# A change to a kernel

A Trainium2 kernel in raw Bass. Each change is traced through the code before it is run; then its result is given, and at the end why.

## The inputs

From the reference program:

~~~python
kernel_name = 'mk_prb_d1_jaxref_r8_e60e9e'
~~~

The reference program's inputs, by name, type and shape:

~~~text
L0_attn_x: float32 [4, 512, 256]
L0_attn_Wq: float32 [2048, 256]
L0_attn_Wk: float32 [2048, 256]
L0_attn_Wv: float32 [2048, 256]
L0_attn_Wa: float32 [2048, 256]
L0_attn_ba: float32 [2048]
L0_attn_Wb: float32 [16, 256]
L0_attn_bb: float32 [16]
L0_attn_conv_q_w: float32 [2048, 1, 4]
L0_attn_conv_q_b: float32 [2048]
L0_attn_conv_k_w: float32 [2048, 1, 4]
L0_attn_conv_k_b: float32 [2048]
L0_attn_conv_v_w: float32 [2048, 1, 4]
L0_attn_conv_v_b: float32 [2048]
L0_attn_Wg: float32 [2048, 256]
L0_attn_ln_g: float32 [128]
L0_attn_ln_b: float32 [128]
L0_attn_Wo: float32 [256, 2048]
L0_ffn_W_router: float32 [256, 8]
L0_ffn_W_gate: float32 [256, 688]
L0_ffn_W_up: float32 [256, 688]
L0_ffn_W_down: float32 [688, 256]
L0_ffn_sA_gate: float32 [256, 8]
L0_ffn_sB_gate: float32 [8, 688]
L0_ffn_sA_up: float32 [256, 8]
L0_ffn_sB_up: float32 [8, 688]
L0_ffn_sA_down: float32 [688, 8]
L0_ffn_sB_down: float32 [8, 256]
L0_ffn_A_gate: float32 [8, 256, 8]
L0_ffn_B_gate: float32 [8, 8, 688]
L0_ffn_A_up: float32 [8, 256, 8]
L0_ffn_B_up: float32 [8, 8, 688]
L0_ffn_A_down: float32 [8, 688, 8]
L0_ffn_B_down: float32 [8, 8, 256]
L0_ffn_expert_bias: float32 [8]
~~~

## The kernel

This version passes the check below. Parts that the changes do not touch are left out, as marked.

~~~python
from contextlib import ExitStack
import concourse.bass as bass
from concourse import mybir
F32 = mybir.dt.float32
ALU = mybir.AluOpType
ACT = mybir.ActivationFunctionType
AX = mybir.AxisListType
B, T, D, H, DH = 4, 512, 256, 16, 128
NP = B * H
NT = B * T
KC = 4
HALO = KC - 1
E, R, DFF = 8, 8, 688
LR = E * R + R
NF = (DFF + 127) // 128
# ... lines 16 to 21 stand in the diff
BL = 4
NB = C // BL
NS = T // C
BP = BL * NP
CW0, CB0 = 0, 3 * KC * H
BA0 = CB0 + 3 * H
BB0 = BA0 + H
# ... lines 29 to 35 left out
PC = B * PT_
# ... lines 37 to 65 left out
def slot_pairs(s):
    u, b = divmod(s, 2)
    return 2 * (u % 2) + b, 4 * (u // 2)
def build(nc, x_tm, wqT, wkT, wvT, waT, wgT, woT, small, w_gate, w_up, w_down, a_gate, b_gate,
# ... lines 70 to 72 left out
    base_d = dram("base_d", (NT, D))
    xnT_d = dram("xnT_d", (128, 2 * B * (HALO + T)))
# ... lines 75 to 83 left out
    with ExitStack() as ctx:
        def sb(name, shape):
            return ctx.enter_context(nc.sbuf_tensor(name, shape, F32))
        def sem(name):
            return ctx.enter_context(nc.semaphore(name))
        SM = sb("SM", [128, NSMALL])
        ident = sb("ident", [128, 128])
        ones = sb("ones", [128, 128])
        mask = {4: sb("mask4", [128, 8]), 8: sb("mask8", [128, 4]), 16: sb("mask16", [128, 2])}
        eps = sb("eps", [128, 4])
        BAH = sb("BAH", [128, H])
        NARENA = 52512
        arena = sb("arena", [128, NARENA])
        CW = SM[:, CW0:CW0 + 3 * KC * H].rearrange("p (x i h) -> p x i h", x=3, i=KC)
# ... lines 98 to 100 left out
        LNG, LNB = SM[:, LN0:LN0 + 1], SM[:, LN0 + 1:LN0 + 2]
# ... lines 102 to 104 left out
        pos = [0]
        XNT_AT = NARENA - 2 * B * (HALO + T)
        def take(n):
            pos[0] += n
            assert pos[0] <= NARENA
            return arena[:, pos[0] - n:pos[0]]
        XNTf = arena[:, XNT_AT:NARENA]
        XNT = XNTf.rearrange("p (k b n) -> p k b n", k=2, b=B)
        W4 = take(4 * 2 * H * DH).rearrange("p (x c n) -> p x c n", x=4, c=2)
        after_w4 = pos[0]
        KQSTf, KBST, VSTf = take(PSC * 2 * C * NP), take(PSC * C * NP), take(PSC * C * NP)
        ASTf, SFSTf, EST = take(PSC * C * NP), take(PSC * C * NP), take(PSC * 7 * NP)
        KQST = KQSTf.rearrange("k (l p e t) -> k p l e t", p=NP, e=2, t=BL)
        VST = VSTf.rearrange("v (l p t) -> v p l t", p=NP, t=BL)
        AST = ASTf.rearrange("v (l p t) -> v p l t", p=NP, t=BL)
        ACC_AT = pos[0]
        ACC = take(NACC * 4 * PC).rearrange("p (s h b n) -> p s h b n", s=NACC, h=4, b=B)
        assert pos[0] <= XNT_AT
        pos[0] = 0
        S = take(NP * DH).rearrange("v (p k) -> v p k", p=NP)
        Xf = [take(2 * C * NP)]
        PT32 = take(16 * DH).rearrange("r (g v) -> r g v", g=16)
        KBT = take(16 * DH).rearrange("r (g k) -> r g k", g=16)
        assert pos[0] <= after_w4
        KQ1 = take(2 * C * NP)
        KB = [take(C * NP).rearrange("k (p t) -> k p t", p=NP) for _ in range(2)]
        VAS = take(4 * 3 * BP).rearrange("v (s r p t) -> v s r p t", s=4, r=3, t=BL)
# ... lines 132 to 136 left out
        OT = take(BP).rearrange("v (p t) -> v p t", t=BL)
        assert pos[0] >= ACC_AT
        PTL = take(8 * DH)
        GL = {n: take(512) for n in (4, 8, 16)}
        G0 = take(2 * 512).rearrange("r (w x) -> r w x", w=2)
        STR = take(2 * 4 * DH).rearrange("k (s g v) -> k s g v", s=2, g=4)
        TMP = take(6 * NP).rearrange("v (p x) -> v p x", x=6)
        XG = take(2 * CH).rearrange("p (k n) -> p k n", k=2)
        WGA = take(2 * 2 * DH).rearrange("p (c n) -> p c n", c=2)
        assert pos[0] <= XNT_AT, (pos[0], XNT_AT)
        WGB = G2[:, 0:2 * 2 * DH].rearrange("p (c n) -> p c n", c=2)
        GST = [STR[:, 0].rearrange("k g v -> k (g v)"), STR[:, 1].rearrange("k g v -> k (g v)"), G0[:, 1], G0[:, 0]]
        KQf = [XNTf[:, 0:2 * C * NP], KQ1]
        KQ = [x.rearrange("k (l p e t) -> k l p e t", p=NP, e=2, t=BL) for x in KQf]
        X = [x.rearrange("v (l p e t) -> v l p e t", p=NP, e=2, t=BL) for x in Xf]
        pos[0] = 0
        WGT = take(2 * H * DH).rearrange("p (c n) -> p c n", c=2)
        GATEf = [take(H * CH)]
# ... lines 155 to 168 stand in the diff
        XIN = take(NX * D).rearrange("p (n d) -> p n d", n=NX)
        XNf = take(NX * D)
        XN = XNf.rearrange("p (n d) -> p n d", n=NX)
        GT = XNf[:, 0:NX * 64].rearrange("p (n a b) -> p n a b", n=NX, a=E)
        EQ = XNf[:, 1024:1024 + NX * 64].rearrange("p (n a b) -> p n a b", n=NX, a=E)
        WEXP = XNf[:, 2048:2048 + NX * LR].rearrange("p (n l) -> p n l", n=NX)
        HID = XNf[:, 0:NF * CH].rearrange("p (f t) -> p f t", f=NF)
        WG = take(2 * DFF).rearrange("p (c f) -> p c f", c=2)
        WU = take(2 * DFF).rearrange("p (c f) -> p c f", c=2)
        WD = take(NF * D).rearrange("p (f d) -> p f d", f=NF)
# ... lines 179 to 183 left out
        BD = take(D)
        WT = take(NT)
        XAf = take(2 * CH)
        XAG, XAU = XAf[:, 0:CH], XAf[:, CH:2 * CH]
        SG = take(2 * CH).rearrange("p (s t) -> p s t", s=2)
        SQ = [x.rearrange("p (n d) -> p n d", n=4) for x in (SG.rearrange("p s t -> p (s t)"), XAf)]
        HAD = take(CH)
        BASE = take(2 * D).rearrange("p (s d) -> p s d", s=2)
# ... lines 192 to 196 left out
        BT = take(NT)[0:H, :]
        assert pos[0] <= XNT_AT
        PS = ctx.enter_context(nc.psum_tensor("PS", [128, 8 * 512], F32))
        def bank(i, n=512, k=1):
            return PS[:, 512 * i:512 * i + n * k]
        ld_x = [sem(f"ld_x{c}") for c in range(4)]
        ld_small, ld_ffn, ld_attn = sem("ld_small"), sem("ld_ffn"), sem("ld_attn")
        consts, masks = sem("consts"), sem("masks")
# ... lines 205 to 228 left out
        zeros, g_stored = sem("zeros"), [sem(f"g_stored{i}") for i in range(2)]
        up_psum, s_updated, s_scaled = sem("up_psum"), sem("s_updated"), sem("s_scaled")
        tr_psum, tr_ready, rd_psum, x_read = sem("tr_psum"), sem("tr_ready"), sem("rd_psum"), sem("x_read")
        r_stored, kc_ready = sem("r_stored"), sem("kc_ready")
        pa_full, pa_done, pd_full, pd_done = sem("pa_full"), sem("pa_done"), sem("pd_full"), sem("pd_done")
        p_head, p_ready, p_ext = sem("p_head"), sem("p_ready"), sem("p_ext")
        pt_psum, pt_ready = sem("pt_psum"), sem("pt_ready")
# ... lines 236 to 248 stand in the diff
        def silu_of(x):
            pp = slice(16 * (x % 4), 16 * (x % 4) + 16)
            dst = VST[:, pp] if x >= 2 * NQ // 3 else KQST[:, pp, :, 1 - x // 4, :]
            return dst, ACC[:, x % NACC].rearrange("p h b (l t) -> p (h b) l t", t=BL)
        def items_of(m, nxt):
            return [x for x in PREP_AT[m] if nxt or x in IN_LAST]
        def a_item(n, x, nxt):
# ... lines 256 to 260 left out
        def chunks(engine, chunk):
            with engine.Fori(0, NS // 4 - 1) as i:
                for q in range(4):
                    chunk(i * 4 + q, i * 2 + q // 2, q % 2, True, True, (i, q))
            for c in range(2):
                chunk(NS - 4 + c, NS // 2 - 2, c, True, True, None)
            chunk(NS - 2, NS // 2 - 1, 0, True, False, None)
            chunk(NS - 1, NS // 2 - 1, 1, False, False, None)
        @block.sync
        def _(sp):
# ... lines 271 to 284 left out
            assert n_ffn == 11
# ... lines 286 to 291 left out
            for b in range(B):
                sp.wait_ge(beta_ready, 2 * b + 2)
                sp.dma_start(beta_d.rearrange("c (s h b t) -> h b (c s) t", s=PSC, h=H, b=B)[:, b],
                             BT[:, T * b:T * (b + 1)].rearrange("h (n t) -> h n t", t=C)).then_inc(beta_stored, 16)
            with sp.Fori(0, NCH) as c:
                for q in range(4):
                    sp.wait_ge(base_ready, c * 4 + q + 1)
                    sp.dma_start(base_d[bass.ds(c * CH + 128 * q, 128), :], BASE[:, q % 2, :]).then_inc(base_stored[q % 2], 16)
            for stored in base_stored:
                sp.wait_ge(stored, 16 * NX // 2 + 16)
            sp.wait_ge(beta_stored, 16 * B)
# ... lines 303 to 340 left out
            def store_products(w, item):
                sp.wait_ge(pa_done, item)
                for s in range(4):
                    rows = r_d[w:w + 1, 520 * s:520 * s + 32 * 2072].rearrange("o (r x) -> (o r) x", x=2072)[:, 0:512]
                    sp.dma_start(rows, G0[s:128:4, w]).then_inc(r_stored, 16)
# ... lines 346 to 358 left out
            def load_xg(col):
                sp.dma_start(XG.rearrange("p k (b n) -> p k b n", b=B), xn_v[:, :, :, bass.ds(col, 128)]).then_inc(xg_in, 16)
            def load_wga(q):
                sp.dma_start(WGA, wg_v[:, :, DH * 4 * q:DH * (4 * q + 2)]).then_inc(wga_in, 16)
# ... lines 363 to 366 left out
            def chunk(n, i, c, nxt, nxt2, early):
                if early:
                    it, q = early
                    sp.wait_ge(corr_full, n * 9 + 2)
                    sp.dma_start(WGB, wg_v[:, :, DH * (4 * q + 2):DH * (4 * q + 4)]).then_inc(wgb_in, 16)
                    for k in range(4):
                        sp.wait_ge(early_gate, n * 4 + k + 1)
                        lo = CH * (4 * q + k)
                        sp.dma_start(gate_d[bass.ds(it, 1), :, lo:lo + CH].rearrange("c v x -> (c v) x"), GST[k]).then_inc(early_stored[k], 16)
                        if k == 1:
                            load_wga((q + 1) % 4)
                    if q == 3:
                        load_xg(it * -128 + (128 * (NCH - 2) + HALO))
                if not nxt:
                    sp.wait_ge(x_read, 1 + n * 16)
                    sp.dma_start(WGT, wgT.rearrange("(c p) n -> p c n", p=128)).then_inc(ld_last, 16)
                    sp.wait_ge(corr_full, n * 9 + 2)
                    sp.dma_start(WO, woT.rearrange("(h p) d -> p h d", p=128)).then_inc(ld_wo, 16)
                for m in range(NB):
# ... lines 386 to 403 left out
                    elif nxt:
# ... lines 405 to 409 left out
                    elif m == 3 and nxt:
# ... lines 411 to 421 left out
            for s in range(4):
                sp.wait_ge(o_stored[s], 32 * NS)
            sp.wait_ge(p_ready, NB * NS)
            sp.wait_ge(p_ext, 7 * (NS - 1) + 4)
            sp.wait_ge(xg_in, 16 * (NCH - 1) + 16)
            sp.wait_ge(wga_in, 16 * (NS - 4) + 16)
            def load_base(c):
                sp.dma_start(BASEC[:, c % 2], base_d.rearrange("(b c t) d -> c t b d", b=B, c=NCH)[c]).then_inc(base_in[c % 2], 16)
# ... lines 430 to 443 stand in the diff
                    sp.dma_start(out[c * 128 + T * q:c * 128 + T * q + 128, :], BASEC[:, c % 2, q, :]).then_inc(out_stored, 16)
                if c + 2 < NCH:
                    sp.wait_ge(out_stored, c * 64 + 64)
                    load_base(c + 2)
            sp.wait_ge(out_stored, NCH * 64)
        @block.gpsimd
        def _(pool):
            tt = nc.gpsimd.tensor_tensor
            pool.dma_start(SM[:, :], small).then_inc(ld_small, 16)
            nc.gpsimd.memset(ident[:, :], 0.0).then_inc(consts, 1)
            nc.gpsimd.memset(tri[:, :, :], 1.0).then_inc(consts, 1)
# ... lines 455 to 461 stand in the diff
                                    base=0, pattern=[[-1, 128]], channel_multiplier=1).then_inc(consts, 1)
            nc.gpsimd.affine_select(out=tri[:, :, :], in_=tri[:, :, :], compare_op=ALU.is_gt, fill=0.0,
                                    base=0, pattern=[[1, E], [-1, E]], channel_multiplier=0).then_inc(consts, 1)
            pool.wait_ge(ld_small, 16)
            tt(BAH[:, :], BA, eps[:, 2:3].to_broadcast([128, H]), ALU.mult).then_inc(half_bias, 1)
            KBS = KBST.rearrange("k (s p l t) -> k s p l t", s=PSC, p=NP, t=BL)
            A4 = ASTf.rearrange("v (l h p t) -> v h l p t", h=2, p=NP // 2, t=BL)
            S4 = SFSTf.rearrange("v (l h p t) -> v h l p t", h=2, p=NP // 2, t=BL)
            blk = SFSTf.rearrange("v (s l o p t) -> v s l o p t", s=PSC, o=2, p=NP, t=BL)[:, :, :, :, :, 3]
            ES = EST.rearrange("v (s r p) -> v s r p", s=PSC, r=7)
            with pool.Fori(0, NPC) as c:
                def suffixes(hf):
# ... lines 474 to 478 left out
                    tt(sf[..., 1], a[..., 2], a[..., 3], ALU.mult).then_inc(sf_step, 1)
                    nc.gpsimd.tensor_copy(sf[..., 2], a[..., 3]).then_inc(sf_step, 1)
                    pool.wait_ge(sf_step, k + 2)
                    tt(sf[..., 0], a[..., 1], sf[..., 1], ALU.mult).then_inc(sf_step, 1)
                    pool.wait_ge(sf_step, k + 3)
                    tt(sf[..., 3], a[..., 0], sf[..., 0], ALU.mult).then_inc(sf_step, 1)
                for x in range(NQ):
                    if NQ // 3 <= x < 2 * NQ // 3:
# ... lines 487 to 489 left out
                        pp = slice(16 * (x - NQ // 3), 16 * (x - NQ // 3) + 16)
                        for s in range(PSC):
                            kb = KBS[:, s, pp]
                            tt(kb, KQST[:, pp, NB * s:NB * (s + 1), 0, :], kb, ALU.mult).then_inc(kb_step, 1)
# ... lines 494 to 498 left out
                for s in range(PSC):
                    tt(ES[:, s, 0:4], blk[:, s, :, 0], blk[:, s, :, 1], ALU.mult).then_inc(sf_step, 1)
                pool.wait_ge(sf_step, c * NSF + 10)
                for s in range(PSC):
                    e8 = ES[:, s, 0:4].rearrange("v (i o) p -> v i o p", o=2)
                    tt(ES[:, s, 4:6], e8[:, :, 0], e8[:, :, 1], ALU.mult).then_inc(sf_step, 1)
                pool.wait_ge(sf_step, c * NSF + 12)
                for s in range(PSC):
                    tt(ES[:, s, 6], ES[:, s, 4], ES[:, s, 5], ALU.mult).then_inc(sf_step, 1)
# ... lines 508 to 513 left out
            def chunk(n, i, c, nxt, nxt2, early):
                d = 1 - c
                Xc = X[c]
                def outputs(m):
# ... lines 518 to 520 left out
                    tt(OT, Xc[:, m, :, 0, :], own, ALU.mult).then_inc(o_step, 1)
                    ov = VAS[:, m % 4, 1]
                    tt(ov, VAS[:, m % 4, 0], Xc[:, m, :, 1, :], ALU.mult).then_inc(o_step, 1)
# ... lines 524 to 526 left out
                    tt(ov, OT, ov, ALU.subtract).then_inc(o_step, 1)
# ... lines 528 to 536 left out
        def _(act):
            act.wait_ge(consts, 7)
# ... lines 539 to 545 left out
            def deviation(c):
                act.wait_ge(ln_var, c + 1)
                nc.scalar.activation(ST8[:, 2, 4 * c:4 * c + 4], ST8[:, 1, 4 * c:4 * c + 4], ACT.Sqrt,
                                     bias=eps[:, 0:1], scale=1.0 / D).then_inc(ln_std, 1)
# ... lines 550 to 567 left out
            for b in range(B):
                bt = BT[:, T * b:T * (b + 1)]
                act.wait_ge(beta_psum, b + 1)
                nc.scalar.activation(bt, bank((5 + b) % 8)[0:H, :], ACT.Sigmoid, bias=BB).then_inc(beta_ready, 1)
                act.wait_ge(beta_ready, 2 * b + 1)
                nc.scalar.mul(bt, bt, 1.0 / DH).then_inc(beta_ready, 1)
            for i in range(4):
                act.wait_ge(wT_psum, i + 1)
                nc.scalar.copy(WT[0:LR, CH * i:CH * (i + 1)], bank(1 + i)[0:LR, :]).then_inc(wT_ready, 1)
# ... lines 577 to 584 left out
            act.wait_ge(beta_stored, 16 * B)
# ... lines 586 to 591 left out
            with act.Fori(0, NPC) as c:
                def last_tap(x, h):
# ... lines 594 to 597 left out
                    nc.scalar.activation(ACC[:, x % NACC, h], raw[:, :, HALO:HALO + PT_], ACT.Identity, bias=CB[:, w, hh:hh + 1],
                                         scale=CW[:, w, KC - 1, hh:hh + 1]).then_inc(job_acc, 1)
# ... lines 600 to 609 left out
                def decays(q):
                    act.wait_ge(a_free, c * (H // 2) + 2 + 2 * q + 2)
                    nc.scalar.activation(AST[:, 16 * q:16 * q + 16], AST[:, 16 * q:16 * q + 16], ACT.Identity, bias=eps[:, 2:3], scale=0.5).then_inc(a_ready, 1)
# ... lines 613 to 670 left out
            for s in range(4):
                rows = r_d[0:1, 520 * s:520 * s + 32 * 2072].rearrange("o (r x) -> (o r) x", x=2072)[:, 0:512]
                act.dma_start(rows, G0[s:128:4, 0]).then_inc(r_stored, 16)
# ... lines 674 to 695 left out
            def gate_sigmoid(q, count):
                act.wait_ge(gate_raw, count)
                g = GATE[0][:, 4 * q:4 * q + 4, :]
                nc.scalar.activation(g, g, ACT.Sigmoid).then_inc(gate_ready, 1)
            def chunk(n, i, c, nxt, nxt2, early):
# ... lines 701 to 730 left out
                for m in range(NB):
# ... lines 732 to 771 left out
                    for h in ([] if nxt else GATE_AT[m]):
                        if h == 0:
                            act.wait_ge(o_ready, n * NB)
                        act.wait_ge(gate_psum, h + 1)
                        nc.scalar.copy(GATE[0][:, h, :], bank(4 + h % 4)).then_inc(gate_raw, 1)
                        if h % 4 == 3:
                            gate_sigmoid(h // 4, h + 1)
# ... lines 779 to 794 stand in the diff
            def mean(c):
                cs = slice(4 * c, 4 * c + 4)
                dve.wait_ge(ld_x[c], 16)
                nc.vector.tensor_reduce(ST8[:, 0, cs], XIN[:, cs, :], AX.X, ALU.add).then_inc(ln_sum, 1)
                dve.wait_ge(ln_sum, c + 1)
                nc.vector.tensor_scalar(ST8[:, 3, cs], ST8[:, 0, cs], -1.0 / D, None, ALU.mult).then_inc(ln_mean, 1)
            def variance(c):
                dve.wait_ge(ln_sq, c + 1)
                nc.vector.tensor_reduce(ST8[:, 1, 4 * c:4 * c + 4], SQ[c % 2], AX.X, ALU.add).then_inc(ln_var, 1)
            def normalise(c):
                cs = slice(4 * c, 4 * c + 4)
# ... lines 806 to 808 left out
                for n in range(4 * c, 4 * c + 4):
                    ins = nc.vector.tensor_scalar(XN[:, n, :], XIN[:, n, :], ST8[:, 3, n:n + 1], ST8[:, 4, n:n + 1], ALU.add, ALU.mult)
# ... lines 811 to 820 left out
            dve.wait_ge(consts, 9)
            for L in (4, 8, 16):
                nc.vector.tensor_reduce(mask[L][:, :], ident[:, :].rearrange("r (j p t) -> r p j t", j=4, t=L), AX.XY, ALU.add).then_inc(masks, 1)
# ... lines 824 to 830 left out
            link(tt(BI[:, :, :], SC[:, :, :], EB.unsqueeze(1).to_broadcast([128, NX, E]), ALU.add))
# ... lines 832 to 834 left out
            link(tt(GT, other, own, ALU.is_gt))
            link(tt(EQ, other, own, ALU.is_equal))
            link(tt(EQ, EQ, tri[:, :, :].unsqueeze(1).to_broadcast([128, NX, E, E]), ALU.mult))
            link(tt(GT, GT, EQ, ALU.add))
            link(nc.vector.tensor_reduce(RK[:, :, :], GT, AX.X, ALU.add))
            link(nc.vector.tensor_scalar(RK[:, :, :], RK[:, :, :], 1.5, None, ALU.is_lt))
            link(tt(RK[:, :, :], RK[:, :, :], SC[:, :, :], ALU.mult))
            link(nc.vector.tensor_reduce(ST8[:, 5, :], RK[:, :, :], AX.X, ALU.add))
            link(nc.vector.tensor_scalar(ST8[:, 5, :], ST8[:, 5, :], 1e-8, None, ALU.add))
            link(nc.vector.reciprocal(ST8[:, 6, :], ST8[:, 5, :]))
            link(nc.vector.tensor_scalar(ST8[:, 6, :], ST8[:, 6, :], 1.0 / R, None, ALU.mult))
            link(tt(RK[:, :, :], RK[:, :, :], ST8[:, 6, :].unsqueeze(2).to_broadcast([128, NX, E]), ALU.mult))
# ... lines 847 to 852 left out
            with dve.Fori(0, NCH) as c:
                wt = WT[0:LR, bass.ds(c * CH, CH)]
                for k, dst in enumerate((XAG, XAU)):
                    dve.wait_ge(xa_psum, c * 2 + k + 1)
                    tt(dst[0:LR, :], bank(4 + k)[0:LR, :], wt, ALU.mult).then_inc(xa_ready, 1)
                for f in range(NF):
                    fr = slice(0, FT[f])
                    dve.wait_ge(gu_sig, c * NF + f + 1)
                    tt(SG[fr, f % 2, :], SG[fr, f % 2, :], bank(2 * (f % 2))[fr, :], ALU.mult).then_inc(gu_silu, 1)
                    dve.wait_ge(gu_silu, c * NF + f + 1)
                    tt(HID[fr, f, :], SG[fr, f % 2, :], bank(2 * (f % 2) + 1)[fr, :], ALU.mult).then_inc(hid_ready, 1)
                dve.wait_ge(had_psum, c + 1)
                tt(HAD[0:LR, :], bank(5)[0:LR, :], wt, ALU.mult).then_inc(had_ready, 1)
                for q in range(4):
                    dve.wait_ge(ffn_psum, c * 4 + q + 1)
                    dve.wait_ge(base_stored[q % 2], c * 32 + 16 * (q // 2) + 16)
                    tt(BASE[:, q % 2, :], bank(6 + q % 2, D), XIN[:, bass.ds(c * 4 + q, 1), :].rearrange("p a d -> p (a d)"), ALU.add).then_inc(base_ready, 1)
            for _ in range(QB):
                nc.vector.nop().then_inc(job_free, 1)
            with dve.Fori(0, NPC) as c:
                for x in range(NQ):
                    w = x * 3 // NQ
                    for pair in range(2):
                        for i in range(TAPS):
                            for h in (2 * pair, 2 * pair + 1):
# ... lines 878 to 885 left out
                                nc.vector.scalar_tensor_tensor(acc, raw[:, :, i:i + PT_], CW[:, w, i, hh:hh + 1], acc,
                                                               ALU.mult, ALU.add).then_inc(job_free if i == TAPS - 1 else tap_add, 1)
            def key_mask(dst, bk, L, count):
                dve.wait_ge(pd_full, count)
                w, size = 32 // L, dst.shape[1]
                rows = size // (8 * w)
                tt(dst.rearrange("r (a p x) -> r a p x", p=w, x=8), bank(bk, size).rearrange("r (a p x) -> r a p x", p=w, x=8),
                   mask[L][:, :].unsqueeze(1).unsqueeze(3).to_broadcast([128, rows, w, 8]), ALU.mult).then_inc(pd_done, 1)
# ... lines 894 to 905 left out
            def chunk(n, i, c, nxt, nxt2, early):
                Xc = X[c]
                def head_sub(b, hf):
# ... lines 909 to 911 left out
                    if b == 0:
                        dve.wait_ge(v_add, n * NB * BL + 1)
                    tt(dst, dst, src, ALU.subtract).then_inc(corr_sub, 1)
                def level_sub(m, k):
# ... lines 916 to 920 left out
                    if k == 0:
                        dve.wait_ge(v_add, (n * NB + m + 1) * BL + 1)
                    tt(dst, dst, src, ALU.subtract).then_inc(corr_sub, 1)
                def state_add(s):
# ... lines 925 to 927 left out
                    tt(dst, dst, bank(4 + s % 2).rearrange("v (g k) -> v g k", g=4), ALU.subtract).then_inc(s_updated, 1)
                def extend(dst, src, factor, L, count):
                    if count:
                        dve.wait_ge(p_ext, n * 7 + count)
                    tt(dst, src, factor.unsqueeze(2).to_broadcast([128, NP, L]), ALU.mult).then_inc(p_ext, 1)
                def far_decay(lo, hi, factor):
                    xs = Xc[:, lo:hi].rearrange("v l p e t -> v l p (e t)")
                    tt(xs, xs, factor.unsqueeze(1).unsqueeze(3).to_broadcast([128, hi - lo, NP, 2 * BL]), ALU.mult).then_inc(nested, 1)
                for m in range(NB):
# ... lines 937 to 942 left out
                    def add(t):
# ... lines 944 to 951 left out
                        tt(W[:, :, t], V[:, :, t], W[:, :, t], ALU.add).then_inc(v_add, 1)
                    def dec(t):
# ... lines 954 to 958 left out
                        tt(xs, xs, A[:, :, t].unsqueeze(2).unsqueeze(3).to_broadcast([128, NP, 2, 3 - t]), ALU.mult).then_inc(x_dec, 1)
                    def weigh(t):
# ... lines 961 to 965 left out
                        tt(TMP[:, :, 0:6 - 2 * t].rearrange("v p (e t) -> v p e t", e=2), GB[:, m % 2, :, t, :, t + 1:4],
                           W[:, :, t].unsqueeze(2).unsqueeze(3).to_broadcast([128, NP, 2, 3 - t]), ALU.mult).then_inc(wg_mul, 1)
                    def sub(t):
# ... lines 969 to 971 left out
                        tt(xs, xs, TMP[:, :, 0:6 - 2 * t].rearrange("v p (e t) -> v p e t", e=2), ALU.subtract).then_inc(x_sub, 1)
# ... lines 973 to 1007 left out
                    tt(Pt[:, :, at:at + 3], W[:, :, 0:3], SF[:, :, 0:3], ALU.mult).then_inc(p_head, 1)
                    sub(2)
                    dve.wait_ge(x_sub, k3 + 3)
                    nc.vector.tensor_copy(Pt[:, :, at + 3], W[:, :, 3]).then_inc(p_ready, 1)
# ... lines 1012 to 1014 left out
                    for bk, (what, w) in enumerate(items_of(m, nxt)):
                        if what == "g4":
                            key_mask(GL[4][:, 256 * w:256 * (w + 1)], bk, 4, d_item(n, (what, w)))
                        elif what == "gl":
                            key_mask(GL[w], bk, w, d_item(n, (what, w)))
                    if m == 0:
                        dve.wait_ge(p_head, n * NB + 1)
                        dve.wait_ge(p_ready, n * NB + 1)
                        dve.wait_ge(vas_in[1], n * 32 + 16)
                        extend(P8[:, :, 0:4], P4, VAS[:, 1, 2, :, 3], 4, 0)
                    if m < NB - 1:
# ... lines 1026 to 1032 left out
                        elif m == 3:
# ... lines 1034 to 1040 left out
                    if m == 2:
                        dve.wait_ge(p_head, n * NB + 3)
                        dve.wait_ge(p_ready, n * NB + 3)
# ... lines 1044 to 1047 left out
                    elif m == 4:
                        dve.wait_ge(p_head, n * NB + 5)
                        dve.wait_ge(p_ready, n * NB + 5)
# ... lines 1051 to 1054 left out
                    elif m == 5 and nxt:
                        dve.wait_ge(p_head, n * NB + 6)
                        dve.wait_ge(p_ready, n * NB + 6)
                        extend(P32[:, :, 16:24], P8, EX[c][:, 3], 8, 4)
                    elif m == 6 and nxt:
                        dve.wait_ge(p_head, n * NB + 7)
                        dve.wait_ge(p_ready, n * NB + 7)
                        dve.wait_ge(vas_in[3], n * 32 + 32)
                        extend(P32[:, :, 24:28], P4, VAS[:, 3, 2, :, 3], 4, 4)
# ... lines 1064 to 1095 stand in the diff
            mm = nc.tensor.matmul
            pe.wait_ge(consts, 9)
            def transposes(c):
                pe.wait_ge(xn_ready, c + 1)
                for k in range(2):
                    for i in range(4):
                        ins = nc.tensor.transpose(bank(2 * c + k)[:, 128 * i:128 * (i + 1)], XN[:, 4 * c + i, 128 * k:128 * (k + 1)], ident[:, :])
                    ins.then_inc(xnT_psum, 1)
            def router(c):
                pe.wait_ge(xnT_ready, 2 * c + 2)
                for i in range(4 * c, 4 * c + 4):
                    at = HALO + 128 * (i % 4)
                    for k in range(2):
                        ins = mm(bank(0)[:, E * i:E * (i + 1)], XNT[:, k, c, at:at + 128], WR[:, k, :], start=(k == 0), stop=(k == 1))
# ... lines 1110 to 1116 left out
            for b in range(B):
                if b == 3:
                    pe.wait_ge(scores, 1)
                for k in range(2):
                    ins = mm(bank((5 + b) % 8)[0:H, :], WB[:, k, :], XNT[:, k, b, HALO:HALO + T], start=(k == 0), stop=(k == 1))
                ins.then_inc(beta_psum, 1)
            pe.wait_ge(rt_step, 15)
            for i in range(NX):
                ins = nc.tensor.transpose(bank(1 + i // 4)[0:LR, 128 * (i % 4):128 * (i % 4 + 1)], WEXP[:, i, :], ident[:, :])
# ... lines 1126 to 1129 left out
            pe.wait_ge(beta_ready, 2 * B)
            with pe.Fori(0, NCH) as c:
                xs = [XNT[:, k, bass.ds(c, 1), HALO:HALO + T].rearrange("p a n -> p (a n)") for k in range(2)]
                for j, a in enumerate((AG, AU)):
                    pe.wait_ge(had_ready, c + 1)
                    for k in range(2):
                        ins = mm(bank(4 + j)[0:LR, :], a[:, k, :], xs[k], start=(k == 0), stop=(k == 1))
                    ins.then_inc(xa_psum, 1)
                for f in range(NF):
                    if f >= 2:
                        pe.wait_ge(hid_ready, c * NF + f - 1)
                    fs = slice(FW * f, FW * f + FT[f])
                    for j, (w, b, xa) in enumerate(((WG, BG, XAG), (WU, BU, XAU))):
                        o = bank(2 * (f % 2) + j)[0:FT[f], :]
                        for k in range(2):
                            mm(o, w[:, k, fs], xs[k], start=(k == 0), stop=False)
                        if f == 0:
                            pe.wait_ge(xa_ready, c * 2 + j + 1)
                        ins = mm(o, b[0:LR, fs], xa[0:LR, :], start=False, stop=True)
# ... lines 1149 to 1153 left out
                for q in range(4):
# ... lines 1155 to 1160 left out
                    mm(bank(6 + q % 2, D), HAD[0:LR, 128 * q:128 * (q + 1)], BD[0:LR, :], start=False, stop=True).then_inc(ffn_psum, 1)
            pe.wait_ge(base_ready, NX)
            pe.wait_ge(ld_attn, 16 * 4)
            with pe.Fori(0, NPC) as c:
# ... lines 1165 to 1169 left out
                for x in range(NQ):
                    for h in range(4):
                        g = 4 * x + h
                        pe.wait_ge(job_free, c * NJ + g + 1)
                        project(bank(g % QB, B * (HALO + PT_)), x * 3 // NQ, 4 * (x % (NQ // 3)) + h, HALO).then_inc(job_full, 1)
# ... lines 1175 to 1212 left out
            def carried(hf):
                for g in range(8):
                    for j in range(4):
                        rows = slice(32 * j, 32 * j + 32)
# ... lines 1217 to 1232 left out
            def gate(h, c, b):
# ... lines 1234 to 1236 left out
                ins.then_inc(gate_psum, 1)
            def chunk(n, i, c, nxt, nxt2, early):
# ... lines 1239 to 1263 left out
                def update(u):
# ... lines 1265 to 1268 left out
                    for gi in range(4):
                        for b in range(2):
                            j, g0 = slot_pairs(2 * u + b)
                            rows = slice(32 * j, 32 * j + 32)
                            ins = mm(bank(4 + b)[:, 128 * gi:128 * (gi + 1)], PT32[rows, g0 + gi, :], KBT[rows, g0 + gi, :], start=True, stop=True)
                    ins.then_inc(up_psum, 1)
                def corr_transposes(m):
# ... lines 1276 to 1278 left out
                    pe.wait_ge(p_ready, n * NB + m + 1)
# ... lines 1280 to 1287 left out
                def corrections(m):
# ... lines 1289 to 1292 left out
                    for g in range(G):
                        for j in range(4):
                            rows = slice(32 * j, 32 * j + 32)
# ... lines 1296 to 1316 left out
                def early_gates():
                    for k in range(4):
# ... lines 1319 to 1327 left out
                        for kt in range(2):
                            ins = mm(bank(6 + k % 2), w[:, kt, DH * (k % 2):DH * (k % 2 + 1)], XG[:, kt, :], start=(kt == 0), stop=(kt == 1))
                        ins.then_inc(early_psum, 1)
                def keep_awake(count):
                    for _ in range(count):
                        mm(bank(7), ident[:, :], PT32[:, 0:4].rearrange("r g v -> r (g v)"), start=True, stop=True)
                for m in range(NB):
# ... lines 1335 to 1344 left out
                    elif m == 0 and nxt:
                        keep_awake(3)
                    for k, s in enumerate(reads):
# ... lines 1348 to 1350 left out
                        elif preps:
# ... lines 1352 to 1361 left out
                    if m < NB - 1:
                        prep_taken(m)
                        corrections(m)
                        for h in ([] if nxt else GATE_AT[m]):
                            if h == 0:
                                pe.wait_ge(ld_last, 16)
# ... lines 1368 to 1370 left out
                                pe.wait_ge(gate_raw, h - 3)
                            gate(h, 0, 4 + h % 4)
                    elif nxt:
                        pe.wait_ge(x_read, 1 + n * 16 + 16)
                        for hf in range(2):
                            pe.wait_ge(pt_ready, n * N_PT + PT_AT[m] + 2 * hf + 2)
                            carried(hf)
# ... lines 1378 to 1410 stand in the diff
    from concourse.bass_utils import run_bass_kernel_spmd
    a = {k: np.asarray(v) for k, v in inputs.items()}
    def attn(k):
        return a["L0_attn_" + k]
    def ffn(k):
        return a["L0_ffn_" + k]
    def per_head(v):
        return np.moveaxis(v.reshape(H, DH, -1), 0, -1).reshape(DH, -1)
    def two_tiles(v):
        return v.reshape(2, 128, -1).transpose(1, 0, 2).reshape(128, -1)
    def rows(v):
# ... lines 1422 to 1426 left out
    small = np.concatenate(
        [per_head(attn(f"conv_{t}_w").reshape(H * DH, KC)) for t in "qkv"]
        + [per_head(attn(f"conv_{t}_b")) for t in "qkv"]
        + [per_head(attn("ba")), np.pad(attn("bb"), (0, 128 - H))[:, None], attn("ln_g")[:, None], attn("ln_b")[:, None],
           two_tiles(attn("Wb").T), rows(ffn("expert_bias")), two_tiles(ffn("W_router"))], axis=1)
    arrays = {
        "x_tm": attn("x").reshape(NT, D),
# ... lines 1434 to 1443 left out
    args.append(nc.dram_tensor("out", (NT, D), F32, kind="ExternalOutput").ap())
# ... lines 1445 to 1447 left out
    return y.reshape(B, T, D)
~~~

## The check

Each version is built for the chip and then run in the instruction-level simulator with its race detector on. The run must end, and the outputs must be finite and agree with the reference within bounds. A version can fail by a data race, a semaphore race, a deadlock, NaN or inf, wrong values, a read of memory that it has not written, or a refusal by the build. The simulator fills memory that was never written with NaN and refuses most reads of bytes that still belong to an earlier tile.

## Change 1, to the kernel above

~~~diff
--- before.py
+++ after.py
@@ -16,6 +16,7 @@
 FW = (DFF + NF - 1) // NF
 FT = [min(FW, DFF - FW * f) for f in range(NF)]
 NX = NT // 128
+NG = NT // 512 * H // 4
 CH = 512
 NCH = NT // CH
 C = 32
@@ -155,14 +156,11 @@
         WO = take(H * D).rearrange("p (h d) -> p h d", h=H)
         OCf = [take(CH * H)]
         BASEC = take(2 * 4 * D).rearrange("p (s q d) -> p s q d", s=2, q=4)
-        SQO = take(2 * CH).rearrange("p (s n) -> p s n", s=2)
-        RSTD = take(2 * CH).rearrange("p (s n) -> p s n", s=2)
-        NRM = take(2 * CH).rearrange("p (s n) -> p s n", s=2)
-        Z = take(2 * CH).rearrange("p (s n) -> p s n", s=2)
-        centre = take(128)
+        SQO = take(4 * CH).rearrange("p (s n) -> p s n", s=4)
+        MEAN4, RSTD4 = take(CH), take(CH)
         OCf.append(take(CH * H))
+        Z = take(8 * CH).rearrange("p (s n) -> p s n", s=8)
         GATEf.append(take(H * CH))
-        assert pos[0] <= XNT_AT
         OC = [x.rearrange("v (l h b t) -> v h b l t", h=H, b=B, t=BL) for x in OCf]
         GATE = [x.rearrange("p (h n) -> p h n", h=H) for x in GATEf]
         pos[0] = after_w4
@@ -236,13 +234,14 @@
         corr_full, corr_sub, nested = sem("corr_full"), sem("corr_sub"), sem("nested")
         v_add, wg_mul, x_dec, x_sub = sem("v_add"), sem("wg_mul"), sem("x_dec"), sem("x_sub")
         o_step, o_ready = sem("o_step"), sem("o_ready")
-        ld_last, ld_wo, centre_ready = sem("ld_last"), sem("ld_wo"), sem("centre_ready")
+        ld_last, ld_wo = sem("ld_last"), sem("ld_wo")
         gate_psum, gate_raw, gate_ready = sem("gate_psum"), sem("gate_raw"), sem("gate_ready")
         oc_in, gate_in, base_in = [[sem(f"{x}_in{i}") for i in range(2)] for x in ("oc", "gate", "base")]
         xg_in, wga_in, wgb_in = sem("xg_in"), sem("wga_in"), sem("wgb_in")
         early_psum, early_gate, early_stored = sem("early_psum"), sem("early_gate"), [sem(f"early_stored{k}") for k in range(4)]
-        cen_psum, squared, var_psum = sem("cen_psum"), sem("squared"), sem("var_psum")
-        rstd, normed, gated = sem("rstd"), sem("normed"), sem("gated")
+        sum_psum, mean_row, mean_psum, centred = sem("sum_psum"), sem("mean_row"), sem("mean_psum"), sem("centred")
+        squared, var_psum, rstd_row, rstd_psum = sem("squared"), sem("var_psum"), sem("rstd_row"), sem("rstd_psum")
+        normed, gated = sem("normed"), sem("gated")
         y_step, fin, out_stored = sem("y_step"), sem("out_tile"), sem("out_stored")
         block = ctx.enter_context(nc.Block())
         x_v = x_tm.rearrange("(n p) d -> p n d", p=128)
@@ -430,14 +429,14 @@
             def load_gates(c):
                 sp.dma_start(GATEf[c % 2], gate_d[NCH - 1 - c]).then_inc(gate_in[c % 2], 16)
             load_outputs(1)
+            sp.wait_ge(gate_psum, H)
             load_gates(1)
             load_base(0)
             load_base(1)
             for c in range(NCH):
                 if c + 2 < NCH:
-                    sp.wait_ge(cen_psum, c * H + H)
+                    sp.wait_ge(gated, c * H + H)
                     load_outputs(c + 2)
-                    sp.wait_ge(gated, c * H + H)
                     load_gates(c + 2)
                 for q in range(4):
                     sp.wait_ge(fin, c * 4 + q + 1)
@@ -455,7 +454,7 @@
             nc.gpsimd.memset(ones[:, :], 1.0).then_inc(consts, 1)
             nc.gpsimd.memset(eps[:, 0:1], 1e-5).then_inc(consts, 1)
             nc.gpsimd.memset(XNT[:, :, :, 0:HALO], 0.0).then_inc(consts, 1)
-            nc.gpsimd.memset(eps[:, 1:2], 1e-5 / DH).then_inc(consts, 1)
+            nc.gpsimd.memset(eps[:, 1:2], 32.0 * 32.0 * 1e-5 / DH).then_inc(consts, 1)
             nc.gpsimd.memset(eps[:, 2:3], 0.5).then_inc(consts, 1)
             pool.wait_ge(consts, 7)
             nc.gpsimd.affine_select(out=ident[:, :], in_=ident[:, :], compare_op=ALU.not_equal, fill=1.0,
@@ -779,16 +778,21 @@
             chunks(act, chunk)
             for s in range(4):
                 act.wait_ge(o_stored[s], 32 * NS)
-            for g in range(NCH * H + 1):
-                if g < NCH * H:
-                    act.wait_ge(cen_psum, g + 1)
-                    nc.scalar.activation(SQO[:, g % 2, :], bank(g % 3), ACT.Square).then_inc(squared, 1)
-                j = g - 1
-                if j >= 0:
-                    act.wait_ge(var_psum, j + 1)
-                    if j >= 2:
-                        act.wait_ge(normed, j - 1)
-                    nc.scalar.activation(RSTD[:, j % 2, :], bank(4 + j % 2), ACT.Abs_reciprocal_sqrt, bias=eps[:, 1:2], scale=1.0 / DH).then_inc(rstd, 1)
+            def mean_row_copy(k):
+                act.wait_ge(sum_psum, k + 1)
+                nc.scalar.mul(MEAN4, bank(0), -1.0 / (32 * DH)).then_inc(mean_row, 1)
+            mean_row_copy(0)
+            for k in range(NG):
+                for j in range(4):
+                    c, h = divmod(4 * k + j, H)
+                    act.wait_ge(centred, 4 * k + j + 1)
+                    if j == 0 and k > 0:
+                        act.wait_ge(var_psum, k)
+                    nc.scalar.activation(SQO[:, j, :].rearrange("v (b l t) -> v b l t", b=B, t=BL), OC[c % 2][:, h], ACT.Square).then_inc(squared, 1)
+                act.wait_ge(var_psum, k + 1)
+                nc.scalar.activation(RSTD4, bank(1), ACT.Abs_reciprocal_sqrt, bias=eps[:, 1:2], scale=32.0 * 32.0 / DH).then_inc(rstd_row, 1)
+                if k + 1 < NG:
+                    mean_row_copy(k + 1)
         @block.vector
         def _(dve):
             tt = nc.vector.tensor_tensor
@@ -1064,32 +1068,41 @@
             chunks(dve, chunk)
             for s in range(4):
                 dve.wait_ge(o_stored[s], 32 * NS)
-            nc.vector.tensor_scalar(centre, ident[:, :], -1.0 / DH, None, ALU.add).then_inc(centre_ready, 1)
             def add_base(c):
                 dve.wait_ge(base_in[c % 2], 16 * (c // 2) + 16)
                 dve.wait_ge(y_step, c * H + H)
                 for q in range(4):
                     acc = BASEC[:, c % 2, q, :]
                     tt(acc, bank(6 + q // 2)[:, D * (q % 2):D * (q % 2 + 1)], acc, ALU.add).then_inc(fin, 1)
-            for g in range(NCH * H + 1):
-                if g >= H + 2 and g % H == 2:
-                    add_base(g // H - 1)
-                if g < NCH * H:
-                    dve.wait_ge(rstd, g + 1)
-                    if g >= 2:
-                        dve.wait_ge(gated, g - 1)
-                    nc.vector.scalar_tensor_tensor(NRM[:, g % 2, :], bank(g % 3), LNG, RSTD[:, g % 2, :], ALU.mult, ALU.mult).then_inc(normed, 1)
-                j = g - 1
-                if j >= 0:
-                    c, h = divmod(j, H)
-                    dve.wait_ge(normed, j + 1)
-                    if c == 0 and h % 4 == 0:
-                        dve.wait_ge(gate_ready, h // 4 + 1)
-                    elif c > 0 and h == 0:
-                        dve.wait_ge(gate_in[c % 2], 16 * ((c - 1) // 2) + 16)
-                    if j >= 2:
-                        dve.wait_ge(y_step, j - 1)
-                    nc.vector.scalar_tensor_tensor(Z[:, j % 2, :], NRM[:, j % 2, :], LNB, GATE[c % 2][:, h, :], ALU.add, ALU.mult).then_inc(gated, 1)
+            def bt(x):
+                return x.rearrange("v (b l t) -> v b l t", b=B, t=BL)
+            def gated_output(j):
+                c, h = divmod(j, H)
+                dve.wait_ge(normed, j + 1)
+                if c == 0 and h % 4 == 0:
+                    dve.wait_ge(gate_ready, h // 4 + 1)
+                elif c > 0 and h == 0:
+                    dve.wait_ge(gate_in[c % 2], 16 * ((c - 1) // 2) + 16)
+                if j >= 8:
+                    dve.wait_ge(y_step, j - 7)
+                nc.vector.scalar_tensor_tensor(bt(Z[:, j % 8, :]), OC[c % 2][:, h], LNB, bt(GATE[c % 2][:, h, :]), ALU.add, ALU.mult).then_inc(gated, 1)
+            for k in range(NG + 1):
+                for j in range(4):
+                    if k < NG:
+                        c, h = divmod(4 * k + j, H)
+                        dve.wait_ge(mean_psum, 4 * k + j + 1)
+                        tt(OC[c % 2][:, h], OC[c % 2][:, h], bt(bank(2 + j)), ALU.add).then_inc(centred, 1)
+                for j in range(4):
+                    if k > 0:
+                        gated_output(4 * (k - 1) + j)
+                    if j == 0 and k >= 5 and k % 4 == 1:
+                        add_base(k // 4 - 1)
+                for j in range(4):
+                    if k < NG:
+                        c, h = divmod(4 * k + j, H)
+                        dve.wait_ge(centred, 4 * k + j + 1)
+                        dve.wait_ge(rstd_psum, 4 * k + j + 1)
+                        nc.vector.scalar_tensor_tensor(OC[c % 2][:, h], OC[c % 2][:, h], LNG, bt(bank(2 + j)), ALU.mult, ALU.mult).then_inc(normed, 1)
             add_base(NCH - 1)
         @block.tensor
         def _(pe):
@@ -1378,33 +1391,53 @@
             chunks(pe, chunk)
             pe.wait_ge(corr_sub, N_SUB * NS)
             pe.wait_ge(pt_ready, N_PT * NS - 4)
-            pe.wait_ge(centre_ready, 1)
             pe.wait_ge(ld_wo, 16)
             pe.wait_ge(gate_raw, H)
-            for g in range(NCH * H + 3):
-                if g < NCH * H:
-                    c, h = divmod(g, H)
+            def sums(k):
+                for j in range(4):
+                    c, h = divmod(4 * k + j, H)
                     if h == 0:
                         pe.wait_ge(oc_in[c % 2], 16 * (c // 2) + 16)
-                    if g >= 3:
-                        pe.wait_ge(normed, g - 2)
-                    mm(bank(g % 3).rearrange("v (b l t) -> v b l t", b=B, t=BL), centre, OC[c % 2][:, h], start=True, stop=True).then_inc(cen_psum, 1)
-                j = g - 1
-                if 0 <= j < NCH * H:
-                    if j >= 2:
-                        pe.wait_ge(rstd, j - 1)
-                    pe.wait_ge(squared, j + 1)
-                    mm(bank(4 + j % 2), ones[:, :], SQO[:, j % 2, :], start=True, stop=True).then_inc(var_psum, 1)
-                j = g - 3
-                if j >= 0:
-                    c, h = divmod(j, H)
-                    pe.wait_ge(gated, j + 1)
-                    if h == 0 and c > 0:
-                        pe.wait_ge(fin, c * 4)
-                    for q in range(4):
-                        ins = mm(bank(6 + q // 2)[:, D * (q % 2):D * (q % 2 + 1)], Z[:, j % 2, 128 * q:128 * (q + 1)], WO[:, h, :],
-                                 start=(h == 0 and q % 2 == 0), stop=(h == H - 1), skip_group_check=True)
-                    ins.then_inc(y_step, 1)
+                    ins = mm(bank(0)[32 * j:32 * j + 32, :].rearrange("v (b l t) -> v b l t", b=B, t=BL), ones[:, 0:32], OC[c % 2][:, h], start=True, stop=True)
+                ins.then_inc(sum_psum, 1)
+            def spread(j, rows):
+                r = slice(32 * j, 32 * j + 32)
+                return mm(bank(2 + j), ones[r, :], rows[r, :], start=True, stop=True)
+            def project_out(j):
+                c, h = divmod(j, H)
+                pe.wait_ge(gated, j + 1)
+                if h == 0 and c > 0:
+                    pe.wait_ge(fin, c * 4)
+                for q in range(4):
+                    ins = mm(bank(6 + q // 2)[:, D * (q % 2):D * (q % 2 + 1)], Z[:, j % 8, 128 * q:128 * (q + 1)], WO[:, h, :],
+                             start=(h == 0 and q % 2 == 0), stop=(h == H - 1), skip_group_check=True)
+                ins.then_inc(y_step, 1)
+            sums(0)
+            for k in range(NG + 2):
+                if k < NG:
+                    pe.wait_ge(mean_row, k + 1)
+                    for j in range(4):
+                        if k > 0:
+                            pe.wait_ge(normed, 4 * (k - 1) + j + 1)
+                        spread(j, MEAN4).then_inc(mean_psum, 1)
+                if k >= 2:
+                    project_out(4 * (k - 2) + 2)
+                    project_out(4 * (k - 2) + 3)
+                if k < NG:
+                    pe.wait_ge(squared, 4 * k + 4)
+                    for j in range(4):
+                        ins = mm(bank(1)[32 * j:32 * j + 32, :], ones[:, 0:32], SQO[:, j, :], start=True, stop=True)
+                    ins.then_inc(var_psum, 1)
+                if k + 1 < NG:
+                    sums(k + 1)
+                if 1 <= k <= NG:
+                    project_out(4 * (k - 1))
+                if k < NG:
+                    pe.wait_ge(rstd_row, k + 1)
+                    for j in range(4):
+                        spread(j, RSTD4).then_inc(rstd_psum, 1)
+                if 1 <= k <= NG:
+                    project_out(4 * (k - 1) + 1)
 def kernel(**inputs):
     import numpy as np
     import concourse.bacc as bacc
~~~

### Trace

1. Hunks in diff order.
- Constants: adds `NG = NT // 512 * H // 4` = 4*16/4 = 16.
- Arena: SQO becomes 4 slots, adds MEAN4 and RSTD4, drops RSTD, NRM and centre, Z becomes 8 slots, OC1/Z/GATE1 move, and the assert against XNT_AT goes.
- Semaphores: centre_ready, cen_psum, rstd go; sum_psum, mean_row, mean_psum, centred, rstd_row, rstd_psum come.
- SP: `gate_psum >= H` before `load_gates(1)`; the `load_outputs(c + 2)` gate changes from cen_psum to gated.
- Pool: eps column 1 scaled by 1024.
- ACT: mean rows, Square from OC, RSTD4 from bank 1.
- DVE: in-place centring and normalising of OC, Z on 8 slots, add_base placement.
- PE: sums to bank 0, variance to bank 1, spreads to banks 2..5, projection in banks 6 and 7.

2. Arena words: WGT 4096, GATE0 to 12288, WO to 16384, OC0 to 24576, BASEC to 26624, SQO to 28672, MEAN4 to 29184, RSTD4 to 29696, OC1 to 37888, Z to 41984, GATE1 to 50176. NARENA is 52512, so `take` accepts it. XNT_AT = 52512-4120 = 48392, so GATE1 covers XNTf[0:1784], which is part of `KQf[0]`. The old GATE1 ended at 47232.

3. Who still uses KQ[0], XG and WGA when GATE1 is loaded? The last chunk has c=1 and by its index uses KQ1; KQ[0] belongs to chunk 14. No next chunk is prepared (`nxt` False), and chunk 14 has `nxt2` False. DVE readers are behind `p_ready >= NB * NS`. PE reads from chunk 14 precede the 16th gate matmul, and `sp.wait_ge(gate_psum, H)` follows it; matmuls complete in program order by the Trainium skill's TensorE page. XG's final load (it=2, column HALO) is unused, since no later chunk runs the early gates, and `sp.wait_ge(xg_in, 16 * (NCH - 1) + 16)` covers it; the chunk-0 gates read XNT. The final unused WGA load is covered: 1 initial + 12 loads = 13*16 = 208 = `16 * (NS - 4) + 16`. The gate body is left out, but its `gate_psum` increment is printed.

4. OC1 now starts at 29696 rather than 30848, and Z lies in the chunk area. The names there (lines 132 to 136) are left out. OC1's DMA follows all o_stored, p_ready and p_ext counts. Z is written by DVE only after the normed chain, which passes through PE and ACT after their `chunks`. No printed reader survives either point.

5. Mean arithmetic. `ones[:, 0:32]` gives 32 identical rows of sums per head; MEAN4 is -sum/4096; the spread over K=32 adds 32 copies: -sum/128. Variance: 1/sqrt(1024*ss/128 + 1024*1e-5/128) is 1/32 of the old value, and 32 copies restore it. Correct.

6. PE placement. Sums use K=128 and output partitions 32j..32j+31 of bank 0, one row tile with four column tiles; each start clears only its quadrant. Spreads use row tile j into bank 2+j, so different row tiles never share a bank. This meets the warning on the PSUM page of the Trainium skill.

7. First trip, k=0. PE `sums(0)` makes sum_psum 1; ACT writes MEAN4, mean_row 1; PE spreads, mean_psum 1..4; DVE centres OC0 heads 0..3, centred 1..4; ACT squares, squared 4; PE writes bank 1, var_psum 1, then runs sums(1). Is bank 0 free? PE waited `mean_row, k + 1`, so the ACT read is over. ACT makes RSTD4, rstd_row 1, then MEAN4 for k=1: the old MEAN4 was read before mean_psum 4, implied by centred 4. PE spreads RSTD4 into banks 2..5: the centring reads ended before squared 4. DVE normalises after rstd_psum, hence after the Square read OC.

8. Next reuse, k=1. `pe.wait_ge(normed, 4 * (k - 1) + j + 1)` protects bank 2+j. SQO waits var_psum 1 at j=0. RSTD4 waits var_psum 2, later in PE order than the previous spreads. Bank 1 is rewritten after rstd_row 1. All reuse closes.

9. Z slots: at j=8, `y_step >= 1` means head 0 was projected. In general DVE trip k needs projections of group k-3, whose last two run in PE trip k-1 from gated values of DVE trip k-2. No cycle.

10. Middle trip, k=5. DVE centres group 5, writes Z for j=16, then add_base(0) waits y_step 16. PE trip 5 spreads the mean, then projects 14 and 15 (gated in DVE trip 4), giving 16. PE's project_out(16) waits gated 17 and fin 4; DVE supplies both. From DVE, ACT needs only centred 24, already issued. Then rstd_psum 24 lets DVE go on. k=9 and 13 repeat with fin 8 and 12. Does bank 6 or 7 get overwritten early? The fin wait at h=0 closes that.

11. Refills. SP c=0 waits gated 16 (DVE trip 4), then loads OC0 and GATE0; sums(8) in PE trip 7 waits oc_in[0] at 32. Gated 16 implies sums, Square and both DVE uses of OC0 are over. c=1 waits gated 32 (DVE trip 8) after fin 4 and out_stored 64; sums(12) is in PE trip 11. Gate counts: chunk 1 needs 16 on slot 1, chunk 2 16 on slot 0, chunk 3 32 on slot 1. They match the loads.

12. Last trips. DVE k=16 only writes gated 61..64. PE k=16 projects 58, 59, 60, 61; k=17 projects 62 and 63; y_step 64 frees add_base(3). SP takes fin 13..16.

13. First use of banks 0..5 in the tail. PE waits corr_sub, pt_ready and gate_raw H. Bank 3, formerly unused in the tail, is first written after mean_row 1, which ACT issues after its chunks. DVE's printed last PSUM readers are the subtractions. Closed.

14. Operands. Each DVE instruction has one PSUM input and fp32 data. OC[c][:, h] has three free dims (b 4 step 4, l 32 step 256, t 4 step 1) and they cannot merge in that order. For tensor_tensor the kernel already uses three free dims. `scalar_tensor_tensor` was only printed with two at most; now it has three in `normed` and `gated`. Does the encoding carry them? The Trainium skill gives `s3s3d3_tt` three 3-D patterns and no immediate, and does not say which layout this instruction takes. This stays a residual risk of a refused build, not a finding.

15. Net three semaphores are added; the full count is not printed. SQO, MEAN4, RSTD4 and Z are all written before read; eps column 1 is written by Pool before consts 7.

16. Weighing: no race, cycle or numeric slip was found. The riskiest new access is GATE1 over XG and KQ[0], closed by `sp.wait_ge(gate_psum, H)` together with the `xg_in` wait before it. A pass is expected, with the three-free-dim `scalar_tensor_tensor` and unprinted chunk buffers as what remains open.

Verdict before the run: it passes the check (chance of passing: 75 in 100).

### Result

The version was refused by the build.

~~~text
AssertionError: scalar_tensor_tensor: in0 lowers to [[52512, 128], [4, 4], [256, 32], [1, 4]], which has 3 free dimensions of more than one element; the compiler back end takes at most two besides the partition dimension (contiguous dimensions merge: slice or rearrange the operand so that they do, or issue one scalar_tensor_tensor per outer index) (the compiler back end: "ScalarTensorTensor instruction requires 2D or 3D inputs")
  line 1478, in kernel: build(nc, *args)
  line 796, in build: @block.vector
  line 1105, in _: nc.vector.scalar_tensor_tensor(OC[c % 2][:, h], OC[c % 2][:, h], LNG, bt(bank(2 + j)), ALU.mult, ALU.mult).then_inc(normed, 1)
~~~

## Trying a fix

Step 14 names the fault but leaves it open: three free dims in `normed` and `gated`. The message's [4, 4], [256, 32], [1, 4] are b, l and t of `OC[c % 2][:, h]`, refused at the `normed` line. The `gated` line reads the same view. Each needs one instruction per b, incrementing only after the fourth.

~~~diff
--- before.py
+++ after.py
@@ -1086,5 +1086,7 @@
                 if j >= 8:
                     dve.wait_ge(y_step, j - 7)
-                nc.vector.scalar_tensor_tensor(bt(Z[:, j % 8, :]), OC[c % 2][:, h], LNB, bt(GATE[c % 2][:, h, :]), ALU.add, ALU.mult).then_inc(gated, 1)
+                for b in range(B):
+                    ins = nc.vector.scalar_tensor_tensor(bt(Z[:, j % 8, :])[:, b], OC[c % 2][:, h, b], LNB, bt(GATE[c % 2][:, h, :])[:, b], ALU.add, ALU.mult)
+                ins.then_inc(gated, 1)
             for k in range(NG + 1):
                 for j in range(4):
@@ -1103,5 +1105,7 @@
                         dve.wait_ge(centred, 4 * k + j + 1)
                         dve.wait_ge(rstd_psum, 4 * k + j + 1)
-                        nc.vector.scalar_tensor_tensor(OC[c % 2][:, h], OC[c % 2][:, h], LNG, bt(bank(2 + j)), ALU.mult, ALU.mult).then_inc(normed, 1)
+                        for b in range(B):
+                            ins = nc.vector.scalar_tensor_tensor(OC[c % 2][:, h, b], OC[c % 2][:, h, b], LNG, bt(bank(2 + j))[:, b], ALU.mult, ALU.mult)
+                        ins.then_inc(normed, 1)
             add_base(NCH - 1)
         @block.tensor
~~~

Each slice of `OC` keeps only [256, 32] and [1, 4], and the bank, gate and Z slices are contiguous runs of 128, so the limit is met. The four slices are disjoint and cover the head; all counts stay. One increment now stands for four DVE instructions, as `xn_ready` likely does in `normalise`. The PE block was never built, so a refusal there, or a race over the moved `GATE1` range, could still show. A pass is more likely. Chance of passing: 80 in 100.

The patched version passed the check.

The run confirms that the build takes both calls once they are issued per b, and that one increment after the fourth slice satisfies the race detector; the patched version was not run on a chip. No hunk was tested alone. The patch cures the fault. It keeps the change's layout and waits, and gives up the single instruction per head: 64 heads now take 256 instructions in each of the two places. The comparison with `xn_ready` guessed at a left-out line.

## Why change 1 failed

The deciding rule comes from the build's message: `scalar_tensor_tensor` takes at most two free dimensions after contiguous ones merge, besides the partition dimension. Before the change both DVE calls met it, because they worked on flat slices of `NRM`, `RSTD`, `Z` and `GATE` and on a flat bank; of the printed instructions after the chunks, only the matmul that increments `cen_psum` read a head of `OC` in that permuted order.

On a chip. The build refuses this version, so no program exists and nothing reaches a chip.

The trace in hindsight. Step 14 reached the place. It derived three unmergeable free dimensions and noted that the instruction had so far been printed with two at most. It then called this "a residual risk of a refused build, not a finding", step 16 expected a pass, and the verdict gave it 75 in 100. Step 14 also says that each DVE instruction has one PSUM input; the `gated` one has none, which breaks no rule.

That `tensor_tensor` takes three says nothing about the other instruction. The patched version shows this: the centring `tt` still uses the three-dimensional view and passes, while both `scalar_tensor_tensor` calls had their operands cut to two. The code gave no example that supported the new form, since the change handed this instruction that view for the first time, in two calls.

Steps 3 and 11, on the reuse of `GATE1`'s range and on the refills, hold in their conclusions: the patched version leaves those waits as they were and passes with the race detector on. Step 11 miscounts in "both DVE uses of OC0": there are three, the centring, the normalising and the gating, and `gated` at 16 implies that all three are over.

To carry over. When a change points `scalar_tensor_tensor` at a permuted view, write out each operand's [step, count] pairs, merge the contiguous ones, and require at most two free dimensions. A `tensor_tensor` accepted on the same view does not show that this instruction is legal.
